# A change to a kernel

A Trainium2 kernel in raw Bass for eight cores. Each change is traced through the code before it is run; then its result is given, and at the end why.

## The inputs

From the reference program:

~~~python
kernel_name = 'mk_recurrent_d2_jaxref_1024_1cded3'
~~~

The reference program's inputs, by name, type and shape, before any split over the cores:

~~~text
L0_attn_x: float32 [8, 2048, 1024]
L0_attn_Wq: float32 [16, 64, 1024]
L0_attn_bq: float32 [16, 64]
L0_attn_Wk: float32 [16, 64, 1024]
L0_attn_bk: float32 [16, 64]
L0_attn_Wv: float32 [16, 64, 1024]
L0_attn_bv: float32 [16, 64]
L0_ffn_w_gate: float32 [2816, 1024]
L0_ffn_w_up: float32 [2816, 1024]
L0_ffn_w_down: float32 [1024, 2816]
L1_attn_norm_w: float32 [1024]
L1_attn_A_w: float32 [1024, 1024]
L1_attn_A_b: float32 [1024]
L1_attn_B_w: float32 [1024, 1024]
L1_attn_C_w: float32 [1024, 1024]
L1_attn_D_w: float32 [1024, 1024]
L1_attn_out_w: float32 [1024, 1024]
L1_attn_out_b: float32 [1024]
L1_ffn_norm_weight: float32 [1024]
L1_ffn_gate_w: float32 [8, 1024]
L1_ffn_w1: float32 [8, 2048, 1024]
L1_ffn_b1: float32 [8, 2048]
L1_ffn_w2: float32 [8, 1024, 2048]
L1_ffn_b2: float32 [8, 1024]
~~~

## The kernel

This version passes the check below. Parts that the changes do not touch are left out, as marked.

~~~python
# ... lines 1 to 3 stand in the diff
import concourse.mybir as mybir
from concourse.bass_types import AP
from concourse.bass_utils import run_bass_kernel_spmd
F32 = mybir.dt.float32
BF16 = mybir.dt.bfloat16
I32 = mybir.dt.int32
I16 = mybir.dt.int16
AF = mybir.ActivationFunctionType
ALU = mybir.AluOpType
AX = mybir.AxisListType
B, S, D = 8, 2048, 1024
NT = S // 128
ND = D // 128
H, HD = 16, 64
NP = H // 2
FFN_I = 2816
NI = FFN_I // 128
MOE_H = 2048
NE = 8
KB = 1024
SBUF_END = 229344
# ... lines 25 to 39 left out
class Prog:
    def __init__(self, which, eng, sems):
        null = _NullEng()
        self.which = which
# ... lines 44 to 53 left out
def run_block(nc, sems, narrative):
    with nc.Block() as block:
        @block.sync
        def _(e):
            narrative(Prog("sync", e, sems))
        @block.gpsimd
        def _(e):
            narrative(Prog("gpsimd", e, sems))
        @block.tensor
        def _(e):
            narrative(Prog("tensor", e, sems))
        @block.vector
        def _(e):
            narrative(Prog("vector", e, sems))
        @block.scalar
        def _(e):
            narrative(Prog("scalar", e, sems))
def alloc_sems(nc, names):
    return {n: nc.semaphore(n).__enter__() for n in names}
SEM_NAMES = ["sx0", "sx1", "sw0", "sw1", "sw2", "sw3", "gw0", "gw1", "gw2",
             "gw3", "gpd", "sac", "sb2", "ted", "ved", "sed", "std0", "std1",
# ... lines 75 to 81 stand in the diff
    def __init__(self, nc, pfx):
        self._nc = nc
        self._pfx = pfx
    def alloc_sbuf_tensor(self, name, shape, dtype, **kw):
        return self._nc.alloc_sbuf_tensor(self._pfx + name, shape, dtype, **kw)
# ... lines 87 to 96 left out
def strided_ap(t, offset, dims):
    b = t[:]
    return AP(b.tensor, b.offset + offset, [list(b.ap[0])] + [list(d) for d in dims])
def done_by(inst, ctr, n=1):
    inst.then_inc(ctr.h, n)
    return (ctr, ctr.bump(n))
def after(eng, *tokens):
    for t in tokens:
        if t is not None:
            eng.wait_ge(t[0].h, t[1])
def make_consts(nc):
    cur = [(nc.sbuf_base + 31) // 32 * 32]
    cs = {}
    def const(name, shape, dtype):
        size = 4 if dtype in (F32, I32) else 2
        for n in shape[1:]:
            size *= n
        cs[name] = nc.alloc_sbuf_tensor_at("k_" + name, shape, dtype, offset=cur[0])
        cur[0] += (size + 31) // 32 * 32
    W8 = NT * NE
    const("ident", [128, 128], BF16)
    const("identf", [128, 128], F32)
    const("negm", [128, 128], BF16)
# ... lines 120 to 126 stand in the diff
    const("nm0", [128, NT], F32)
    const("bst", [128, 4 * 12], F32)
    const("bs1", [128, 12], F32)
    const("rsum", [128, 8], F32)
    const("tri", [128, 128], BF16)
    const("ones", [128, 128], BF16)
    const("b1s", [128, 128], F32)
    const("abs", [128, ND], F32)
    const("nwa", [128, ND], F32)
# ... lines 136 to 152 left out
CAP = 640
NBLK = CAP // 128
SLOTS = NE * CAP
# ... lines 156 to 159 left out
def make_l1(nc, dram, pq, cs, big, pfx="e_"):
    x_h = dram["x1"]
# ... lines 162 to 168 left out
    ident, tri, ones, b1s, abs_ = (cs[n] for n in ("ident", "tri", "ones", "b1s", "abs"))
    nwa, nw2a, gwf, gws, rcs, zcol = (cs[n] for n in ("nwa", "nw2a", "gwf", "gws", "rcs",
                                                      "zcol"))
    mv, bst, rstd, c0, a1, c1, a2, c2, rq = (cs[n] for n in (
        "mv", "bs1", "rstd", "c0", "a1", "c1", "a2", "c2", "rq"))
    nn, sq, rr, lg, pw = (cs[n] for n in ("nn", "sq", "rr", "lg", "pw"))
# ... lines 175 to 177 left out
    def place(name, shape, dtype, off):
        return nc.alloc_sbuf_tensor_at(pfx + name, shape, dtype, offset=off)
# ... lines 180 to 199 left out
    def gate_set(tag, goff, woff):
        gs = {}
# ... lines 202 to 216 left out
    xt2 = [place(f"xt2{i}", [128, D], F32, zTa + i * 4 * KB) for i in range(4)]
# ... lines 218 to 230 left out
    def start(p, bank, fb_free, bufs, k_nw2, k_id, k_pw):
        V, A, T, G, Y = p.ve, p.se, p.te, p.gp, p.sy
        zb, zTt, tb, xr, nw2b = (bufs[n] for n in ("zb", "zTt", "tb", "xr", "nw2b"))
# ... lines 234 to 317 left out
        l1 = L1()
        l1.norm = norm
        l1.rest = lambda k_gu, k_dn, k_xst, k_fill: rest(
            p, k_gu, k_dn, k_xst, k_fill, k_con, k_tri, k_id, k_t, k_tst, k_zst, k_lg)
        return l1
    def rest(p, k_gu, k_dn, k_xst, k_fill, k_con, k_tri, k_id, k_t, k_tst, k_zst, k_lg):
        V, A, T, G, Y = p.ve, p.se, p.te, p.gp, p.sy
# ... lines 325 to 347 left out
        def load_piece():
# ... lines 349 to 365 left out
            piece_tok[k] = done_by(G.dma_start(out=d_, in_=s_), sem, 16)
# ... lines 367 to 370 left out
        def prep_abcd(nk, gs, extra=None):
# ... lines 372 to 405 left out
        k_m = done_by(V.tensor_tensor(msk[:], oh1[:], oh2[:], ALU.add), p.ved)
# ... lines 407 to 454 left out
        k_g = {n: {} for n in "abcd"}
        n_ch = [0]
        k_hT = {}
        carry = {}
        def abcd(nk, gs, meanwhile=None):
# ... lines 460 to 648 left out
        def gate_tile(tc, ks):
# ... lines 650 to 652 left out
            k = done_by(A.activation(g_, g_, AF.Identity, bias=c0[:, tc:tc + 1],
                                     scale=rstd[:, tc:tc + 1]), p.sed)
# ... lines 655 to 692 left out
        def load_x(tc):
            if tc < NT:
                after(Y, k_ab if tc == 0 else None, k_x2f.get(tc - 4))
                k_x2[tc] = done_by(Y.dma_start(
                    out=xt2[tc % 4][:], in_=x_h.ap()[tc * 128:(tc + 1) * 128, :]),
                    p.xts[tc % 4], 16)
        for tc in range(3):
            load_x(tc)
        for tc in range(NT):
# ... lines 702 to 704 left out
            k_n = done_by(A.activation(ot[r][:], xt2[r][:], AF.Identity,
                                       bias=c0[:, tc:tc + 1], scale=rstd[:, tc:tc + 1]),
# ... lines 707 to 722 left out
            k_m = done_by(V.tensor_tensor(ot[r][:], ot[r][:], gy[:, tc * D:(tc + 1) * D],
# ... lines 724 to 733 left out
MAGIC = 4194304.0
def make_l0(nc, dram, pq, psum, cs, big, new_l1, pfx="a_"):
    x_h = dram["x"]
    s0_h = dram["s0"]
    x1_h = dram["x1"]
    wg_h = dram["wg_img"]
    wd_h = dram["wd_img"]
# ... lines 741 to 747 stand in the diff
    xn_at = w_at + 48 * KB
    k_at = xn_at + 16 * KB
    q_at = k_at + 32 * KB
    v_at = q_at + 16 * KB
    zone = v_at + NP * NT * 130 * 2
    wT = place("wT", [128, ND * 3 * D], BF16, w_at)
    xnT = [place(f"xnT{i}", [128, ND * 512], BF16, xn_at + i * 8 * KB) for i in range(2)]
    kT = place("kT", [128, NP * S], BF16, k_at)
    qT = [place(f"qT{i}", [128, NP * 512], BF16, q_at + i * 8 * KB) for i in range(2)]
# ... lines 757 to 760 left out
    xt = place("xt", [128, D], F32, zone + 12 * KB)
# ... lines 762 to 764 left out
    xf = [place(f"xf{i}", [128, D], F32, zone + 4 * i * KB) for i in range(3)] + [xt]
    HW = FFN_I // 2
    qz = zone + 26 * KB
    qb = [place(f"qb{i}", [128, HW], F32, qz + i * HW * 4) for i in range(3)]
    cq = [place(f"cq{i}", [128, HW], BF16, qz + 3 * HW * 4 + i * HW * 2) for i in range(3)]
# ... lines 770 to 776 stand in the diff
    nw2b = place("nw2b", [128, D], F32, w_at + 140 * KB)
    sb = place("sb", [128, D], F32, zone)
    gb = place("gb", [128, D], F32, zone + 4 * KB)
    xr = place("xr", [128, D], F32, zone + 8 * KB)
    zTt = [place(f"zTt{i}", [128, D], BF16, zone + (12 + 2 * i) * KB) for i in range(2)]
    zb = place("zb", [128, D], BF16, zone + 16 * KB)
    tb = place("tb", [128, D], BF16, zone + 18 * KB)
    hqT = place("hqT", [128, FFN_I], BF16, zone + 20 * KB)
    def b3(ap, w):
        return AP(ap.tensor, ap.offset, [list(ap.ap[0]), list(ap.ap[1]), [0, w]])
    def narrative(p):
        V, A, T, G, Y = p.ve, p.se, p.te, p.gp, p.sy
# ... lines 789 to 816 stand in the diff
            V.bn_stats(s6[:, 6:12], buf[:, 512:1024])
            V.drain()
            V.bn_aggr(mv0[:, 2 * i:2 * i + 2], s6)
# ... lines 820 to 826 stand in the diff
            after(V, k)
            k_st[i] = done_by(V.scalar_tensor_tensor(
                nm0[:, i:i + 1], mv0[:, 2 * i:2 * i + 1], -1.0, rs0[:, i:i + 1],
                ALU.mult, ALU.mult), p.ved)
        fb = [0]
        fb_free = {}
        def bank():
            b = 6 + fb[0] % 2
            fb[0] += 1
            after(T, fb_free.get(b))
            return b
        k_xnT = {}
        k_q = {}
        k_k = {}
        k_v = {}
# ... lines 842 to 851 stand in the diff
                              p.sed)
        def turn_tile(i):
# ... lines 854 to 890 stand in the diff
                                xnT[c % 2][:, j * 512:(j + 1) * 512],
                                start=(j == 0), stop=(j == ND - 1))
# ... lines 893 to 900 stand in the diff
                fb_free[b] = k_q[c, hp] = done_by(A.activation(
                    dst[:, hp * 512:(hp + 1) * 512], pq[b], AF.Identity,
                    bias=bqs[:, hp:hp + 1], scale=0.125), p.sed)
            else:
                fb_free[b] = k_k[c, hp] = done_by(A.activation(
                    dst[:, hp * S + c * 512: hp * S + (c + 1) * 512], pq[b], AF.Identity,
                    bias=bks[:, hp:hp + 1], scale=1.0), p.sed)
            yield
# ... lines 909 to 915 stand in the diff
                                start=(j == 0), stop=(j == ND - 1))
                if j % 2 == 1 and j < ND - 1:
                    yield
            k = done_by(inst, p.ted)
            chunk_done[c] = k
            after(V, k, k_bv if (c, t4) == (0, 0) else None)
            src = AP(pq[b].tensor, pq[b].offset,
                     [list(pq[b].ap[0]), [128, 4], [64, 2], [1, 64]])
            bv = strided_ap(bvb, vh * 512, [[128, 4], [64, 2], [1, 64]])
            dst = strided_ap(vsb, vh * 4 * NT * 130 + tc * 130,
                             [[NT * 130, 4], [65, 2], [1, 64]])
# ... lines 927 to 938 stand in the diff
        def step():
            if cur[1] is None:
                if urgent:
                    cur[0], cur[1] = urgent.pop(0)
                elif tasks:
                    cur[0], cur[1] = tasks.pop(0)
                else:
                    return False
            if next(cur[1], "end") == "end":
                done.add(cur[0])
                cur[1] = None
                return step()
            return True
        def need(tags):
            while not all(t in done for t in tags):
                if not step():
                    assert all(t in done for t in tags), tags
        k_row = {}
        k_cfree = {}
        k_qfree = {}
        def quant_v(src_done, sl, w):
            q_, s_ = qb[sl][:, 0:w], sc[sl]
            nb = w // 16
            s_, r_ = s_[:, 0:nb], s_[:, nb:2 * nb]
            r3 = q_.rearrange("p (b w) -> p b w", w=16)
            after(V, src_done, k_qfree.get(sl))
            V.tensor_reduce(s_.rearrange("p (b o) -> p b o", o=1), r3,
                            axis=AX.X, op=ALU.max, apply_absolute_value=True)
            V.drain()
            yield
            V.tensor_scalar(s_, s_, 1.0 / 6.0, 1e-12, ALU.mult, ALU.max)
# ... lines 970 to 994 stand in the diff
            after(G, k)
# ... lines 996 to 1001 stand in the diff
                units.append((dram["wgu"].ap()[w * FFN_I + i * 128: w * FFN_I + (i + 1) * 128, :],
                              D, wg_h.ap()[:, (2 * i + w) * D:(2 * i + w + 1) * D]))
        for d in range(8):
            for c0, cw in ((0, 1024), (1024, 1024), (2048, 768)):
                units.append((dram["wd"].ap()[d * 128:(d + 1) * 128, c0:c0 + cw], cw,
                              wd_h.ap()[:, d * FFN_I + c0: d * FFN_I + c0 + cw]))
        k_img = {}
        def load_unit(u):
            if u < len(units):
                src, w, _ = units[u]
                after(Y, k_qfree.get(u % 3))
                k_row[u] = done_by(Y.dma_start(out=qb[u % 3][:, 0:w], in_=src),
                                   p.wls[u % 3], 16)
        k_wtr = {}
        def turn_unit(u, k):
            _, w, dst = units[u]
            b = bank()
            bk = pq[b].bitcast(BF16)
            after(T, k)
            for j in range(w // 128):
                inst = T.transpose(bk[:, j * 128:(j + 1) * 128],
                                   cq[u % 3][:, j * 128:(j + 1) * 128], ident[:])
                if j == 3:
                    yield
            k_cfree[u % 3] = done_by(inst, p.ted)
            o_ = wst[u % 2][:, 0:w]
            if u % 2:
                after(A, k_cfree[u % 3], k_img.get(u - 2))
                fb_free[b] = k = done_by(A.activation(o_, bk[:, 0:w], AF.Identity, scale=1.0),
                                         p.sed)
            else:
                after(V, k_cfree[u % 3], k_img.get(u - 2))
                fb_free[b] = k = done_by(V.tensor_copy(o_, bk[:, 0:w]), p.ved)
            after(Y, k)
            k_img[u] = done_by(Y.dma_start(out=dst, in_=o_), p.wss[u % 2], 16)
            yield
# ... lines 1038 to 1068 stand in the diff
                try:
                    next(g)
# ... lines 1071 to 1110 stand in the diff
        k_sf = {}
        k_so = {}
        n_so = [0]
        pend_s = []
        loops = [(qt, hp, kc) for qt in range(4) for hp in range(NP)
                 for kc in range(4 * qt + 4)]
        last_of_qt = {qt: max(i for i, l in enumerate(loops) if l[0] == qt)
                      for qt in range(4)}
        def s_half(qt, hp, hf, k):
            b = bank()
            after(T, k)
            for tt in range(2):
                for h in range(2):
                    o0 = (tt * 2 + h) * 65
# ... lines 1125 to 1151 left out
        def av(u):
            qt, hp, kc = loops[u]
            nkc = 4 * qt + 4
            off = max(0, kc - 4 * qt) * 128
            after(T, k_exp[u], k_ev.get("po") if kc == 0 else None)
            for h in range(2):
                o0 = hp * NT * 130 + kc * 130 + h * 65
# ... lines 1159 to 1162 left out
            if kc == nkc - 1:
# ... lines 1164 to 1166 left out
                k_ev["po"] = k = done_by(A.activation(sT[:], psum[0:65, 2048:3072],
                                                      AF.Identity, scale=1.0), p.sed)
                for hf in range(2):
                    urgent.append((("s", qt, hp, hf), s_half(qt, hp, hf, k)))
        k_wg = {}
        slices = [(0, 4), (4, 4), (8, 3), (11, 4), (15, 4), (19, 3)]
        img_next = [0]
# ... lines 1174 to 1187 stand in the diff
            off = max(0, kc - 4 * qt) * 128
            b = 2 * (u % 2)
            if kc == 0:
                tags = [("q", qt, hp)]
                for c in range(qt + 1):
                    tags.append(("k", c, hp))
                    tags += [("v", c, hp // 4, t4) for t4 in range(4)]
                need(tags)
# ... lines 1196 to 1204 left out
            if diag:
                for h in range(2):
                    inst = T.matmul(pq[b + h][:, off:off + 128], ident[:], negm[:],
                                    start=False, stop=True)
            k_qk[u] = qk_last[qt] = done_by(inst, p.ted)
            if kc == nkc - 1:
                qk_hp[qt, hp] = k_qk[u]
            after(A, k_qk[u], k_av.get(u - 3))
            pb = pq[b]
            k_exp[u] = done_by(A.activation(
# ... lines 1215 to 1234 stand in the diff
                if img_next[0] == 4 and hp >= 3 and ("w", 2 * sum(slices[4]) - 1) in done:
                    load_slice(4, qk_hp[3, 2])
                    img_next[0] = 5
                if img_next[0] == 5 and hp >= 6 and ("w", 2 * sum(slices[5]) - 1) in done:
                    load_slice(5, qk_hp[3, 5])
                    img_next[0] = 6
        av(len(loops) - 1)
        quant_steps(10 ** 6 - 1)
# ... lines 1243 to 1246 left out
        k_attn = k_av[len(loops) - 1]
        n_u = len(units)
        after(Y, k_attn, qk_last[3], k_img[n_u - 1], k_img[n_u - 2])
        k_wd = done_by(Y.dma_start(out=wd[:], in_=wd_h.ap()), p.wdl, 16)
        k_s0 = [k_so[n_so[0] - 1], k_so[n_so[0] - 2]]
        k_nw2 = done_by(Y.dma_start(out=nw2b[:],
# ... lines 1253 to 1260 stand in the diff
        k_hq = {}
        k_hT = {}
        k_dn = {}
        k_gu = {}
        k_x1l = {}
        k_sl = {}
        k_x1 = {}
        k_x1f = {}
        k_sg = {}
# ... lines 1270 to 1291 stand in the diff
            after(T, k_xq[t])
            for j in range(ND):
# ... lines 1294 to 1300 stand in the diff
            i0, n = slices[s]
            w = n * 128
            b = 2 * (s % 2)
            hf = s // 3
            after(T, k_xqT[t], k_wg[s] if t == 0 else None)
            for half in range(2):
                after(T, k_h.get((half, s % 2)))
                for j in range(ND):
                    inst = T.matmul(pq[b + half][:, 0:w], xqT[t % 2][:, j * 128:(j + 1) * 128],
                                    strided_ap(wg, (2 * i0 + half) * D + j * 128,
                                               [[2 * D, n], [1, 128]]),
                                    start=(j == 0), stop=(j == ND - 1))
                k = done_by(inst, p.ted)
                if half == 0:
                    after(A, k, k_qfree.get(hf) if s % 3 == 0 else None)
                    o0 = (i0 - 11 * hf) * 128
                    d_ = qb[hf][:, o0:o0 + w]
                    k_h[0, s % 2] = k_s = done_by(A.activation(d_, pq[b][:, 0:w], AF.Silu),
                                                  p.sed)
            k_gu[t] = k
# ... lines 1321 to 1344 stand in the diff
            k_sl[t] = done_by(Y.dma_start(out=sb[:], in_=s0_h.ap()[t * 128:(t + 1) * 128, :]),
                              p.sls, 16)
            after(Y, k_x1f.get(t - 2), k_xst.get(t - 2))
# ... lines 1348 to 1426 stand in the diff
    p.ve.bn_stats(stt[:, 0:6], xtile[:, 0:512])
    p.ve.bn_stats(stt[:, 6:12], xtile[:, 512:1024])
# ... lines 1429 to 1445 left out
    inst = p.se.activation(xn_out, xtile, AF.Identity,
                           bias=stt[:, 12:13], scale=stt[:, 15:16])
    if out2 is not None:
        inst = p.se.activation(out2, xtile, AF.Identity,
                               bias=stt[:, 12:13], scale=stt[:, 15:16])
    return inst
def make_l1_attn(nc, dram, pq, pfx="c_"):
    x_h = dram["x1"]
# ... lines 1454 to 1462 left out
    xt = [nc.alloc_sbuf_tensor(f"xt{i}", [128, D], F32) for i in range(2)]
# ... lines 1464 to 1476 left out
    ident = nc.alloc_sbuf_tensor("ident_s", [128, 128], BF16)
    stats = nc.alloc_sbuf_tensor("stats", [128, 32], F32)
# ... lines 1479 to 1485 left out
    def narrative(p):
        p.gp.dma_start(out=ident[:], in_=id_h.ap()).then_inc(p.gpd.h, 16)
# ... lines 1488 to 1505 left out
        for (dst, row) in ((nwb, nwr), (obb, obr)):
            for vh in range(2):
# ... lines 1508 to 1515 left out
                p.se.activation(dst[:, vh * 512:(vh + 1) * 512], bank[:],
                                AF.Identity, scale=1.0).then_inc(p.sed.h, 1)
# ... lines 1518 to 1526 left out
        for i in range(NT):
# ... lines 1528 to 1538 left out
            _emit_layernorm(p, xn1t[sl][:], xt[sl][:], stt).then_inc(p.sed.h, 1)
# ... lines 1540 to 1566 left out
            p.se.activation(xn2b[sl][:], tmp[:], AF.Identity,
                            scale=stt[:, 2:3]).then_inc(p.sed.h, 1)
# ... lines 1569 to 1594 left out
        for nk in range(ND):
# ... lines 1596 to 1608 left out
            for w in range(4):
                for ch in range(4):
# ... lines 1611 to 1628 left out
                    elif w == 1:
                        p.se.activation(gb_[:, ch * 512:(ch + 1) * 512], bank[:],
                                        AF.Identity, scale=1.0).then_inc(p.sed.h, 1)
# ... lines 1632 to 1703 left out
def make_l1_ffn(nc, dram, pq, pfx="d_"):
    x_h = dram["x1"]
# ... lines 1706 to 1717 left out
    xt = [nc.alloc_sbuf_tensor(f"xt{i}", [128, D], F32) for i in range(2)]
    tmp = nc.alloc_sbuf_tensor("tmp", [128, D], F32)
    tb = [nc.alloc_sbuf_tensor(f"tb{i}", [128, D], BF16) for i in range(2)]
# ... lines 1721 to 1726 left out
    b1s = nc.alloc_sbuf_tensor("b1s", [128, 128], F32)
# ... lines 1728 to 1732 left out
    ident = nc.alloc_sbuf_tensor("ident_s", [128, 128], BF16)
    stats = nc.alloc_sbuf_tensor("stats", [128, 32], F32)
# ... lines 1735 to 1742 left out
    def narrative(p):
        p.gp.dma_start(out=ident[:], in_=id_h.ap()).then_inc(p.gpd.h, 16)
# ... lines 1745 to 1762 left out
        for vh in range(2):
# ... lines 1764 to 1769 left out
            p.se.activation(nwb[:, vh * 512:(vh + 1) * 512], bank[:],
                            AF.Identity, scale=1.0).then_inc(p.sed.h, 1)
# ... lines 1772 to 1777 left out
        for i in range(NT):
# ... lines 1779 to 1811 left out
            p.se.activation(tb[sl][:], tmp[:], AF.Identity,
                            scale=stt[:, 2:3]).then_inc(p.sed.h, 1)
# ... lines 1814 to 1833 left out
        for tc in range(NT):
# ... lines 1835 to 1846 left out
            p.se.activation(gl[:, tc * NE:(tc + 1) * NE], bank[:, 0:NE],
                            AF.Identity, scale=1.0).then_inc(p.sed.h, 1)
# ... lines 1849 to 1888 left out
        for e in range(NE):
# ... lines 1890 to 1917 left out
            for vh in range(2):
# ... lines 1919 to 1923 left out
                p.se.activation(b2b[:, vh * 512:(vh + 1) * 512], bank[:],
                                AF.Identity, scale=1.0).then_inc(p.sed.h, 1)
# ... lines 1926 to 2057 left out
    dram = {}
    for n, sh in _EXT_INPUTS:
        dram[n] = nc.dram_tensor(n, sh, F32, kind="ExternalInput")
    for n, sh in _INTERNALS:
        dram[n] = nc.dram_tensor(n, sh, F32, kind="Internal")
    for n, sh in _INTERNALS_BF:
        dram[n] = nc.dram_tensor(n, sh, BF16, kind="Internal")
    dram["out"] = nc.dram_tensor("out", [S, D], F32, kind="ExternalOutput")
    psum = nc.alloc_psum_tensor("psum", [128, 4096], F32)
    pq = [psum[:, 512 * i:512 * (i + 1)] for i in range(8)]
# ... lines 2068 to 2073 left out
    cs, big = make_consts(nc)
# ... lines 2075 to 2077 left out
        l1, k_gu, k_dn, k_xst, k_fill = layer0(p)
# ... lines 2079 to 2094 left out
    bk = np.asarray(inputs["L0_attn_bk"], dtype=np.float32).reshape(H * HD)
# ... lines 2096 to 2160 left out
~~~

## The check

Each version is built for the chip and then run in the instruction-level simulator with its race detector on. The run must end, and the outputs must be finite and agree with the reference within bounds. A version can fail by a data race, a semaphore race, a deadlock, NaN or inf, wrong values, a read of memory that it has not written, or a refusal by the build. The simulator fills memory that was never written with NaN and refuses most reads of bytes that still belong to an earlier tile. The race detector takes semaphore waits and drains, with what follows from them, as order. Queue order serves between TensorE's matmuls and transposes, except in the row-tile case below; on another engine it does not order a compute instruction's write after an earlier compute instruction's read, whatever the distance. It also counts as data races, when nothing orders them, two engines on one PSUM bank and 32-partition quadrant, reads included; two matmuls from different row tiles of one tiling mode into one bank and quadrant; and two Pool instructions in which different Q7 cores both read or both write the same 16 partitions, the cores being counted from each operand's start partition. A wait on an engine's compute instruction covers its earlier compute instructions. Most reads of SBUF or PSUM bytes last written under another tensor's name are refused, padding included.

## Change 1, to the kernel above

~~~diff
--- before.py
+++ after.py
@@ -1,3 +1,4 @@
+import itertools
 import numpy as np
 import ml_dtypes
 import concourse.bass as bass
@@ -75,7 +76,7 @@
              "stx0", "stx1", "pod", "scs", "zfs", "lxc", "bvs", "xls", "sls",
              "wdl", "tls", "zls", "zst", "tst", "tris", "obrs", "ows"]
 SEM_GROUPS = {"rings": 8, "wfs": 3, "xts": 8, "xrs": 3, "b2s": 2, "oss": 2, "gas": 4,
-              "fin": 4, "wqs": 6, "lxs": 5, "lxg": 4, "wls": 3, "wss": 2, "sos": 2, "wgs": 6,
+              "fin": 4, "wqs": 10, "lxs": 5, "lxg": 4, "wls": 3, "wss": 2, "sos": 2, "wgs": 6,
               "x1l": 2, "x1w": 2}
 SEM_NAMES += [f"{g}{i}" for g, n in SEM_GROUPS.items() for i in range(n)]
 class _NSWrap:
@@ -120,7 +121,6 @@
     const("bqs", [128, ND], F32)
     const("bks", [128, ND], F32)
     const("mv0", [128, 2 * NT], F32)
-    const("ckb", [128, 1], F32)
     const("ve0", [128, NT], F32)
     const("pw", [128, 4], F32)
     const("rs0", [128, NT], F32)
@@ -741,7 +741,7 @@
     def place(name, shape, dtype, off):
         return nc.alloc_sbuf_tensor_at(pfx + name, shape, dtype, offset=off)
     ident, identf, negm = cs["ident"], cs["identf"], cs["negm"]
-    ckb, ve0, pw = cs["ckb"], cs["ve0"], cs["pw"]
+    ve0, pw = cs["ve0"], cs["pw"]
     bqs, bks = cs["bqs"], cs["bks"]
     mv0, rs0, nm0, bst, rsum = cs["mv0"], cs["rs0"], cs["nm0"], cs["bst"], cs["rsum"]
     w_at = big
@@ -770,7 +770,9 @@
     sz = qz + 18 * HW
     sc = [place(f"sc{i}", [128, 2 * (HW // 16)], F32, sz + i * 704) for i in range(3)]
     xqT = [place(f"xqT{i}", [128, D], BF16, sz + 3 * 704 + i * 2 * KB) for i in range(2)]
-    assert sz + 3 * 704 + 4 * KB <= SBUF_END, sz + 3 * 704 + 4 * KB
+    xt2 = place("xt2", [128, D], F32, sz + 3 * 704)
+    zt = place("zt", [128, 512], BF16, sz + 3 * 704 + 4 * KB)
+    assert sz + 3 * 704 + 5 * KB <= SBUF_END, sz + 3 * 704 + 5 * KB
     wg = place("wg", [128, 2 * NI * D], BF16, w_at)
     wd = place("wd", [128, 8 * FFN_I], BF16, w_at + 88 * KB)
     x1t = [place(f"x1t{i}", [128, D], F32, w_at + (132 + 4 * i) * KB) for i in range(2)]
@@ -789,28 +791,40 @@
         for t, h in ((ident, "ident"), (negm, "negm")):
             k_id = done_by(G.dma_start(out=t[:], in_=dram[h].ap()), p.gpd, 16)
         k_w = {}
-        for i, (n, col) in enumerate((("q0", 0), ("k0", D), ("v0", 2 * D), ("q1", 512),
-                                      ("k1", D + 512), ("v1", 2 * D + 512))):
-            k_w[n] = done_by(G.dma_start(
-                out=wT[:].rearrange("p (j c) -> p j c", j=ND)[:, :, col:col + 512],
+        pieces = [("q", 0, 0, 256), ("k", 0, D, 256), ("v", 0, 2 * D, 512),
+                  ("q", 1, 256, 256), ("k", 1, D + 256, 256),
+                  ("q", 2, 512, 256), ("k", 2, D + 512, 256), ("v", 1, 2 * D + 512, 512),
+                  ("q", 3, 768, 256), ("k", 3, D + 768, 256)]
+        for i, (n, g, col, w) in enumerate(pieces):
+            k_w[n, g] = done_by(G.dma_start(
+                out=wT[:].rearrange("p (j c) -> p j c", j=ND)[:, :, col:col + w],
                 in_=dram["wqkvT"].ap().rearrange("(j p) c -> p j c", p=128)
-                [:, :, col:col + 512]), p.wqs[i], 16)
-            if n == "v0":
+                [:, :, col:col + w]), p.wqs[i], 16)
+            if (n, g) == ("v", 0):
                 k_bv = done_by(G.dma_start(
                     out=bvb[:], in_=dram["bv_row"].ap().partition_broadcast(128)),
                     p.bvs, 16)
         k_ld = {}
+        k_xf = {}
+        def x_buf(i):
+            return i if i < 4 else 3 + (i + 1) % 2
+        def load_x(i):
+            n = x_buf(i)
+            if i >= 5:
+                after(Y, k_xf[i - 2])
+            k_ld[i] = done_by(Y.dma_start(out=(xf + [xt2])[n][:],
+                                          in_=x_h.ap()[i * 128:(i + 1) * 128, :]), p.lxs[n], 16)
         for i in range(4):
-            k_ld[i] = done_by(Y.dma_start(out=xf[i][:], in_=x_h.ap()[i * 128:(i + 1) * 128, :]),
-                              p.lxs[i], 16)
+            load_x(i)
         for t, h in ((bqs, "bq_act"), (bks, "bk_act"), (identf, "ident")):
             k_con = done_by(Y.dma_start(out=t[:], in_=dram[h].ap()), p.lxc, 16)
+        load_x(4)
         k_one = done_by(V.memset(strided_ap(vsb, 64, [[65, 2 * NP * NT], [1, 1]]), 1.0), p.ved)
         V.memset(pw[:, 0:3], -0.5)
-        V.memset(pw[:, 3:4], 0.5)
-        k_ckb = done_by(V.memset(ckb[:], 1.2 * MAGIC), p.ved)
+        k_pw = done_by(V.memset(pw[:, 3:4], 0.5), p.ved)
         k_st = {}
-        def bn(i, buf):
+        def bn(i):
+            buf = (xf + [xt2])[x_buf(i)]
             after(V, k_ld[i])
             s6 = bst[:, (i % 4) * 12:(i % 4) * 12 + 12]
             V.bn_stats(s6[:, 0:6], buf[:, 0:512])
@@ -820,7 +834,7 @@
             V.drain()
             k = done_by(V.tensor_scalar(ve0[:, i:i + 1], mv0[:, 2 * i + 1:2 * i + 2], 1e-5,
                                         None, ALU.add), p.ved)
-            after(G, k, k_ckb)
+            after(G, k, k_pw)
             k = done_by(G.tensor_tensor(rs0[:, i:i + 1], ve0[:, i:i + 1], pw[:, 0:1],
                                         ALU.pow), p.pod)
             yield
@@ -842,10 +856,10 @@
         k_qk = {}
         qk_last = {}
         k_tr = {}
-        k_xf = {}
         chunk_done = {}
         done = set()
-        def norm_tile(i, buf):
+        def norm_tile(i):
+            buf = (xf + [xt2])[x_buf(i)]
             after(A, k_ld[i], k_st[i], k_tr.get(i - 2))
             k_xf[i] = done_by(A.activation(xnb[i % 2][:], buf[:], AF.Identity,
                                            bias=nm0[:, i:i + 1], scale=rs0[:, i:i + 1]),
@@ -854,37 +868,24 @@
             c = i // 4
             b = bank()
             bk = pq[b].bitcast(BF16)
+            assert c < 2 or all(tag in done for tag, _ in chunk_tasks(c - 2))
             after(T, k_xf[i], k_id if i == 0 else None)
             for j in range(ND):
                 inst = T.transpose(bk[:, j * 128:(j + 1) * 128],
                                    xnb[i % 2][:, j * 128:(j + 1) * 128], ident[:])
+                if j == 3:
+                    yield
             k_tr[i] = done_by(inst, p.ted)
             after(V, k_tr[i], chunk_done.get(c - 2))
             fb_free[b] = k_xnT[c] = done_by(V.tensor_copy(
                 strided_ap(xnT[c % 2], (i % 4) * 128, [[512, ND], [1, 128]]),
                 bk.rearrange("p (j c) -> p j c", j=ND)), p.ved)
-        def load_xt(i):
-            after(Y, k_xf[i - 1])
-            k_ld[i] = done_by(Y.dma_start(out=xt[:], in_=x_h.ap()[i * 128:(i + 1) * 128, :]),
-                              p.lxs[4], 16)
-        def norm_chunk(c):
-            for i in range(4 * c, 4 * c + 4):
-                load_xt(i)
-                yield
-                g = bn(i, xt)
-                next(g)
-                yield
-                yield
-                next(g, None)
-                norm_tile(i, xt)
-                yield
-                yield
-                turn_tile(i)
-                yield
+            yield
         def qk_group(which, c, hp):
             b = bank()
+            assert c == 0 or all(("x", i) in done for i in range(4 * c, 4 * c + 4))
             base, dst = (0, qT[c % 2]) if which == "q" else (D, kT)
-            after(T, k_w[which + str(hp // 4)], k_xnT[c])
+            after(T, k_w[which, hp // 2], k_xnT[c])
             for j in range(ND):
                 inst = T.matmul(pq[b], wT[:, j * 3 * D + base + hp * 128:
                                           j * 3 * D + base + hp * 128 + 128],
@@ -893,8 +894,7 @@
                 if j % 2 == 1 and j < ND - 1:
                     yield
             k = done_by(inst, p.ted)
-            if hp == NP - 1:
-                chunk_done[c] = k
+            chunk_done[c] = k
             after(A, k, k_con)
             if which == "q":
                 after(A, qk_last.get(c - 2))
@@ -909,7 +909,8 @@
         def v_group(c, vh, t4):
             tc = 4 * c + t4
             b = bank()
-            after(T, k_w["v" + str(vh)], k_xnT[c])
+            assert c == 0 or all(("x", i) in done for i in range(4 * c, 4 * c + 4))
+            after(T, k_w["v", vh], k_xnT[c])
             for j in range(ND):
                 inst = T.matmul(pq[b], xnT[c % 2][:, j * 512 + t4 * 128: j * 512 + t4 * 128 + 128],
                                 wT[:, j * 3 * D + 2 * D + vh * 512: j * 3 * D + 2 * D + vh * 512 + 512],
@@ -927,12 +928,14 @@
             fb_free[b] = k_v[c, vh] = done_by(V.tensor_tensor(dst, src, bv, ALU.add), p.ved)
             yield
         def chunk_tasks(c):
-            for half in range(2):
-                for w in "qk":
-                    for hp in range(4 * half, 4 * half + 4):
+            def qk(*hps):
+                for hp in hps:
+                    for w in "qk":
                         yield (w, c, hp), qk_group(w, c, hp)
+            def v(vh):
                 for t4 in range(4):
-                    yield ("v", c, half, t4), v_group(c, half, t4)
+                    yield ("v", c, vh, t4), v_group(c, vh, t4)
+            return itertools.chain(qk(0), v(0), qk(1, 2, 3), v(1), qk(4, 5, 6, 7))
         urgent = []
         tasks = []
         cur = [None, None]
@@ -970,25 +973,17 @@
             V.drain()
             V.reciprocal(r_, s_)
             V.drain()
-            yield
             return done_by(V.tensor_tensor(r3, r3, b3(r_, 16), ALU.mult), p.ved)
-        def quant_c(k, sl, w, on_scalar):
-            q_, c_ = qb[sl][:, 0:w], cq[sl][:, 0:w]
-            if on_scalar:
-                after(A, k, k_cfree.get(sl))
-                k = done_by(A.activation(c_, q_, AF.Square, scale=831.9), p.sed)
-                after(A, k)
-                return done_by(A.activation(c_, c_, AF.Identity, bias=ckb[:], scale=1.0), p.sed)
-            after(V, k, k_cfree.get(sl))
-            hi = q_.bitcast(I16)
-            hi = AP(hi.tensor, hi.offset + 1, [list(hi.ap[0]), [2, w]])
-            V.tensor_scalar(c_.bitcast(I16), hi, 0x7F80, None, ALU.bitwise_and)
-            V.drain()
-            return done_by(V.tensor_scalar(c_, c_, 1.0, 1.5 * MAGIC, ALU.max, ALU.mult), p.ved)
+        def quant_c(k, sl, w):
+            after(A, k, k_cfree.get(sl))
+            return done_by(A.activation(cq[sl][:, 0:w], qb[sl][:, 0:w], AF.Abs, scale=MAGIC),
+                           p.sed)
         def quant_g(k, sl, w):
             q_, c_, s_ = qb[sl][:, 0:w], cq[sl][:, 0:w], sc[sl][:, 0:w // 16]
             r3 = q_.rearrange("p (b w) -> p b w", w=16)
             after(V, k)
+            V.tensor_scalar(c_, c_, 1.5 * MAGIC, None, ALU.max)
+            V.drain()
             k = done_by(V.tensor_tensor(q_, q_, c_, ALU.add), p.ved)
             after(G, k)
             k = done_by(G.tensor_tensor(q_, q_, c_, ALU.subtract), p.pod)
@@ -996,6 +991,17 @@
             k_qfree[sl] = k = done_by(G.tensor_tensor(
                 c_.rearrange("p (b w) -> p b w", w=16), r3, b3(s_, 16), ALU.mult), p.pod)
             return k
+        k_xq = {}
+        def x_load(t):
+            if t < NT:
+                after(Y, k_qfree.get(2))
+                k_ld[t] = done_by(Y.dma_start(out=qb[2][:, 0:D],
+                                              in_=x_h.ap()[t * 128:(t + 1) * 128, :]),
+                                  p.xls, 16)
+        def x_norm(t):
+            after(A, k_ld[t])
+            k_xf[t] = done_by(A.activation(qb[2][:, 0:D], qb[2][:, 0:D], AF.Identity,
+                                           bias=nm0[:, t:t + 1], scale=rs0[:, t:t + 1]), p.sed)
         units = []
         for i in range(NI):
             for w in range(2):
@@ -1038,31 +1044,42 @@
         def quant_units():
             load_unit(0)
             load_unit(1)
-            k_c = {}
             k_m = {}
             for u in range(len(units) + 1):
-                g = iter(())
                 if u < len(units):
                     w = units[u][1]
                     g = quant_v(k_row[u], u % 3, w)
                     next(g)
-                    yield
-                    next(g)
-                if u >= 1:
-                    k_m[u - 1] = quant_g(k_c[u - 1], (u - 1) % 3, units[u - 1][1])
-                load_unit(u + 2)
-                if u >= 2:
-                    urgent.append((("w", u - 2), turn_unit(u - 2, k_m[u - 2])))
                 yield
                 if u < len(units):
                     k = finish(g)
-                    yield
+                yield
+                load_unit(u + 2)
+                yield
+                if u >= 1:
+                    urgent.append((("w", u - 1), turn_unit(u - 1, k_m[u - 1])))
+                if u < len(units):
                     if u >= 3:
                         need([("w", u - 3)])
-                    k_c[u] = quant_c(k, u % 3, w, on_scalar=(u % 3 != 0))
-                    yield
-            u = len(units) - 1
-            urgent.append((("w", u), turn_unit(u, k_m[u])))
+                    k = quant_c(k, u % 3, w)
+                yield
+                if u < len(units):
+                    k_m[u] = quant_g(k, u % 3, w)
+                yield
+            x_load(0)
+            yield
+            yield
+            x_norm(0)
+            yield
+            g = quant_v(k_xf[0], 2, D)
+            next(g)
+            yield
+            k = finish(g)
+            yield
+            k = quant_c(k, 2, D)
+            yield
+            k_xq[0] = quant_g(k, 2, D)
+            x_load(1)
             yield
         def finish(g):
             while True:
@@ -1071,40 +1088,51 @@
                 except StopIteration as e:
                     return e.value
         quant = quant_units()
-        q_total = len(units) * 4 + 2
+        q_total = len(units) * 5 + 13
         q_done = [0]
         def quant_steps(n):
             while q_done[0] < n:
                 q_done[0] += 1
                 if next(quant, "end") == "end":
                     q_done[0] = 10 ** 6
-        gs = [bn(i, xf[i]) for i in range(4)]
-        for i in range(4):
-            next(gs[i])
+        gs = [bn(i) for i in range(4)]
+        for i in range(5):
+            if i < 4:
+                next(gs[i])
             if i:
                 next(gs[i - 1], None)
-                norm_tile(i - 1, xf[i - 1])
-                turn_tile(i - 1)
-        next(gs[3], None)
-        norm_tile(3, xf[3])
-        turn_tile(3)
+                norm_tile(i - 1)
+                for _ in turn_tile(i - 1):
+                    pass
         after(T, k_con)
-        first = list(chunk_tasks(0))
-        for n, (tag, t) in enumerate(first[:12]):
-            tasks.append((tag, t))
-            need([tag])
-            quant_steps(n)
-        tasks.extend(first[12:])
-        for c in range(1, 4):
-            tasks.append((("n", c), norm_chunk(c)))
+        load_x(5)
+        for c in range(4):
             tasks.extend(chunk_tasks(c))
-        k_zero = done_by(G.memset(xqT[0][:], 0.0), p.pod)
-        after(Y, k_zero)
-        z_ = xqT[0][:]
-        k_fill = done_by(Y.dma_start(
-            out=dram["xs"].ap().rearrange("(p r) d -> p r d", p=128),
-            in_=AP(z_.tensor, z_.offset, [list(z_.ap[0]), [0, SLOTS // 128], [1, D]])),
-            p.zfs, 16)
+        need([t[0] for t in tasks[:6]])
+        aux = {}
+        gn = {}
+        def x_event(u, what, i):
+            aux.setdefault(u, []).append((what, i))
+        for c, u0, gap, a1_, a2_ in ((1, 1, 5, 2, 4), (2, 36, 8, 3, 6), (3, 100, 10, 4, 8)):
+            for n in range(4):
+                i, u = 4 * c + n, u0 + gap * n
+                if i > 5:
+                    x_event(u - gap - gap // 2 + 4, "load", i)
+                x_event(u, "stats", i)
+                x_event(u + a1_, "norm", i)
+                x_event(u + a2_, "turn", i)
+        def aux_steps(u):
+            for what, i in aux.get(u, ()):
+                if what == "load":
+                    load_x(i)
+                elif what == "stats":
+                    gn[i] = bn(i)
+                    next(gn[i])
+                elif what == "norm":
+                    next(gn[i], None)
+                    norm_tile(i)
+                else:
+                    urgent.append((("x", i), turn_tile(i)))
         k_exp = {}
         k_av = {}
         k_ev = {}
@@ -1174,14 +1202,19 @@
         def load_slice(s, k_room):
             i0, n = slices[s]
             us = [u for u in range(2 * i0, 2 * (i0 + n))]
-            after(Y, k_room, k_img[us[-1]], k_img[us[-2]])
-            k_wg[s] = done_by(Y.dma_start(
+            after(A, k_room, k_img[us[-1]], k_img[us[-2]])
+            k_wg[s] = done_by(A.dma_start(
                 out=wg[:, 2 * i0 * D: 2 * (i0 + n) * D],
                 in_=wg_h.ap()[:, 2 * i0 * D: 2 * (i0 + n) * D]), p.wgs[s], 16)
         qk_hp = {}
-        q0_ = 12
+        rate = (3.0, 1.5, 1.0, 1.0)
+        cost = []
+        for qt, hp, kc in loops:
+            w = (512 - max(0, kc - 4 * qt) * 128) / 512
+            cost.append(max(0.2 + 0.86 * w + 0.45 * rate[qt] * (hp < 5 or qt < 3),
+                            0.2 + 0.82 * w + 0.12 * rate[qt] + 0.35))
+        total = sum(cost) * 0.95
         spent = 0.0
-        total = sum(512 - max(0, kc - 4 * qt) * 128 for qt, hp, kc in loops)
         credit = 0.0
         for u, (qt, hp, kc) in enumerate(loops):
             nkc = 4 * qt + 4
@@ -1215,20 +1248,17 @@
                 strided_ap(es[u % 3], off, [[512, 2], [1, 512 - off]]),
                 AP(pb.tensor, pb.offset + off, [list(pb.ap[0]), [512, 2], [1, 512 - off]]),
                 AF.Exp), p.sed)
-            left = last_of_qt[qt] - u + 1
-            open_ = sum(1 for t in tasks if t[0][1] <= qt + 1) * 4
-            credit += open_ / left if qt < 3 else 0.0
+            aux_steps(u)
+            credit += rate[qt]
             n = int(credit)
             credit -= n
-            for _ in range(max(n, 1)):
+            for _ in range(n + min(2, 2 * len(urgent))):
                 step()
-            if urgent:
-                step()
-            spent += 512 - off
-            quant_steps(int(q0_ + (q_total - q0_) * min(1.0, spent / (total * 0.97))))
+            spent += cost[u]
+            quant_steps(int(q_total * min(1.0, spent / total)))
             if u >= 1:
                 av(u - 1)
-            if qt == 3 and ("v", 3, 1, 3) in done:
+            if ("k", 3, NP - 1) in done:
                 while img_next[0] < 4 and ("w", 2 * sum(slices[img_next[0]]) - 1) in done:
                     load_slice(img_next[0], chunk_done[3])
                     img_next[0] += 1
@@ -1253,8 +1283,7 @@
                                     in_=dram["normw2_row"].ap().partition_broadcast(128)),
                         p.lxc, 16)
         k_zone = k_s0 + [k_img[n_u - 1], k_img[n_u - 2], k_ev["po"], k_sf[0]]
-        l1 = new_l1(p, bank, fb_free, dict(zb=zb, zTt=zTt, tb=tb, xr=xr, nw2b=nw2b), k_nw2, k_id, k_ckb)
-        k_xq = {}
+        l1 = new_l1(p, bank, fb_free, dict(zb=zb, zTt=zTt, tb=tb, xr=xr, nw2b=nw2b), k_nw2, k_id, k_pw)
         k_xqT = {}
         k_g = {}
         k_h = {}
@@ -1270,22 +1299,6 @@
         k_gs = {}
         k_xst = {}
         k_sbf = {}
-        def drive(g):
-            try:
-                next(g)
-            except StopIteration as e:
-                return e.value
-            return None
-        def x_load(t):
-            if t < NT:
-                after(Y, k_qfree.get(2))
-                k_ld[t] = done_by(Y.dma_start(out=qb[2][:, 0:D],
-                                              in_=x_h.ap()[t * 128:(t + 1) * 128, :]),
-                                  p.xls, 16)
-        def x_norm(t):
-            after(A, k_ld[t])
-            k_xf[t] = done_by(A.activation(qb[2][:, 0:D], qb[2][:, 0:D], AF.Identity,
-                                           bias=nm0[:, t:t + 1], scale=rs0[:, t:t + 1]), p.sed)
         def x_turn(t):
             b = bank()
             bk = pq[b].bitcast(BF16)
@@ -1294,7 +1307,7 @@
                 inst = T.transpose(bk[:, j * 128:(j + 1) * 128],
                                    cq[2][:, j * 128:(j + 1) * 128], ident[:])
             k_cfree[2] = done_by(inst, p.ted)
-            after(A, k_cfree[2], k_gu.get(t - 2), k_fill if t == 0 else None)
+            after(A, k_cfree[2], k_gu.get(t - 2))
             fb_free[b] = k_xqT[t] = done_by(A.activation(xqT[t % 2][:], bk, AF.Identity,
                                                          scale=1.0), p.sed)
         def gate_up(t, s):
@@ -1321,24 +1334,23 @@
             after(V, k, k_s)
             k_h[1, s % 2] = k_g[hf] = done_by(V.tensor_tensor(d_, pq[b + 1][:, 0:w], d_,
                                                               ALU.mult), p.ved)
-        def h_turn(t, part):
-            b = bank()
-            bk = pq[b].bitcast(BF16)
-            c0, n = ((0, 8), (8, 3), (11, 8), (19, 3))[part]
-            hf = part // 2
-            if t == 0 and part == 0:
+        def h_turn(t, hf):
+            after(T, k_hq[t, hf])
+            if t == 0 and hf == 0:
                 after(A, *k_zone)
-            after(T, k_hq[t, hf])
-            for c in range(n):
-                o0 = (c0 + c - 11 * hf) * 128
-                inst = T.transpose(bk[:, c * 128:(c + 1) * 128], cq[hf][:, o0:o0 + 128],
-                                   ident[:])
-            k_cfree[hf] = k = done_by(inst, p.ted)
-            after(A, k, k_dn.get(t - 1))
-            fb_free[b] = k_hT[t] = done_by(A.activation(
-                hqT[:, c0 * 128:(c0 + n) * 128], bk[:, 0:n * 128], AF.Identity, scale=1.0),
-                p.sed)
-        def down_loads(t):
+            for c0, n in ((11 * hf, 8), (11 * hf + 8, 3)):
+                b = bank()
+                bk = pq[b].bitcast(BF16)
+                for c in range(n):
+                    o0 = (c0 + c - 11 * hf) * 128
+                    inst = T.transpose(bk[:, c * 128:(c + 1) * 128], cq[hf][:, o0:o0 + 128],
+                                       ident[:])
+                k_cfree[hf] = k = done_by(inst, p.ted)
+                after(A, k, k_dn.get(t - 1))
+                fb_free[b] = k_hT[t] = done_by(A.activation(
+                    hqT[:, c0 * 128:(c0 + n) * 128], bk[:, 0:n * 128], AF.Identity, scale=1.0),
+                    p.sed)
+        def tail_loads(t):
             after(Y, k_sbf.get(t - 1))
             if t == 0:
                 after(Y, *k_zone)
@@ -1348,79 +1360,98 @@
             k_x1l[t] = done_by(Y.dma_start(out=x1t[t % 2][:],
                                            in_=x_h.ap()[t * 128:(t + 1) * 128, :]),
                                p.x1l[t % 2], 16)
-        def down(t):
+        def down(t, half):
             after(T, k_hT[t], k_wd if t == 0 else None, k_gs.get(t - 1))
-            for half in range(2):
-                for c in range(NI):
-                    inst = T.matmul(pq[4 + half], hqT[:, c * 128:(c + 1) * 128],
-                                    strided_ap(wd, half * 4 * FFN_I + c * 128,
-                                               [[FFN_I, 4], [1, 128]]),
-                                    start=(c == 0), stop=(c == NI - 1))
+            for c in range(NI):
+                inst = T.matmul(pq[4 + half], hqT[:, c * 128:(c + 1) * 128],
+                                strided_ap(wd, half * 4 * FFN_I + c * 128,
+                                           [[FFN_I, 4], [1, 128]]),
+                                start=(c == 0), stop=(c == NI - 1))
             k_dn[t] = done_by(inst, p.ted)
-            after(A, k_dn[t], k_sg.get(t - 1))
-            k_gs[t] = done_by(A.activation(gb[:], psum[:, 2048:3072], AF.Silu), p.sed)
+        def residual(t):
             after(V, k_gs[t], k_sl[t])
             k_sbf[t] = k = done_by(V.tensor_tensor(gb[:], gb[:], sb[:], ALU.mult), p.ved)
             after(G, k, k_x1l[t])
             k_sg[t] = k_x1[t] = done_by(G.tensor_tensor(x1t[t % 2][:], x1t[t % 2][:], gb[:],
                                                         ALU.add), p.pod)
+        def x1_store(t):
             after(Y, k_x1[t])
             k_xst[t] = done_by(Y.dma_start(out=x1_h.ap()[t * 128:(t + 1) * 128, :],
                                            in_=x1t[t % 2][:]), p.x1w[t % 2], 16)
-        x_load(0)
-        x_norm(0)
-        k_xq[0] = quant_g(quant_c(finish(quant_v(k_xf[0], 2, D)), 2, D, False), 2, D)
-        x_load(1)
+        k_zero = done_by(G.memset(zt[:], 0.0), p.pod)
+        ZP = 8
+        zr = SLOTS // 128 // ZP
+        def zero_piece(i):
+            if not 0 <= i < ZP:
+                return None
+            after(Y, k_zero)
+            z_ = zt[:]
+            return done_by(Y.dma_start(
+                out=dram["xs"].ap().rearrange("(p r) d -> p r d", p=128)
+                [:, i * zr:(i + 1) * zr, :],
+                in_=AP(z_.tensor, z_.offset, [list(z_.ap[0]), [0, 2 * zr], [1, 512]])),
+                p.zfs, 16)
         x_turn(0)
+        k_c = {}
+        k_fill = None
         for t in range(NT + 2):
             live, prev, more = t < NT, 0 <= t - 1 < NT, t + 1 < NT
-            nrm = iter(())
-            if 0 <= t - 2 < NT:
-                nrm = l1.norm(t - 2, x1t[t % 2], k_x1, k_x1f)
+            done_ = 0 <= t - 2 < NT
+            nrm = l1.norm(t - 2, x1t[t % 2], k_x1, k_x1f) if done_ else iter(())
+            if done_:
+                after(A, k_dn[t - 2], k_sg.get(t - 3))
+                k_gs[t - 2] = done_by(A.activation(gb[:], psum[:, 2048:3072], AF.Silu), p.sed)
             if more:
                 x_norm(t + 1)
+            if prev:
+                k_hq[t - 1, 1] = quant_g(k_c[1], 1, HW)
+            if done_:
+                residual(t - 2)
+            if prev:
+                tail_loads(t - 1)
+            if done_:
+                x1_store(t - 2)
             if live:
                 gate_up(t, 0)
             if prev:
                 h_turn(t - 1, 0)
+            if more:
+                k = finish(quant_v(k_xf[t + 1], 2, D))
+            if live:
+                gate_up(t, 1)
+            if more:
+                k = quant_c(k, 2, D)
+            if live:
+                gate_up(t, 2)
+            if prev:
                 h_turn(t - 1, 1)
             if more:
-                qx = quant_v(k_xf[t + 1], 2, D)
-                next(qx)
-            if live:
-                gate_up(t, 1)
-            next(nrm, None)
-            if more:
-                kc = quant_c(finish(qx), 2, D, True)
-            if live:
-                gate_up(t, 2)
-            if more:
-                k_xq[t + 1] = quant_g(kc, 2, D)
+                k_xq[t + 1] = quant_g(k, 2, D)
                 x_load(t + 2)
+            k_fill = zero_piece(t - 2) or k_fill
             next(nrm, None)
             if live:
-                q0 = quant_v(k_g[0], 0, HW)
-                next(q0)
                 gate_up(t, 3)
-                kc0 = quant_c(finish(q0), 0, HW, True)
+            if live:
+                k = finish(quant_v(k_g[0], 0, HW))
                 gate_up(t, 4)
-                k_hq[t, 0] = quant_g(kc0, 0, HW)
-            if prev:
-                down_loads(t - 1)
+                k = quant_c(k, 0, HW)
             next(nrm, None)
             if live:
+                k_hq[t, 0] = quant_g(k, 0, HW)
                 gate_up(t, 5)
             if more:
                 x_turn(t + 1)
+            next(nrm, None)
             if prev:
-                h_turn(t - 1, 2)
-                h_turn(t - 1, 3)
+                down(t - 1, 0)
             if live:
-                k_hq[t, 1] = quant_g(quant_c(finish(quant_v(k_g[1], 1, HW)), 1, HW, True), 1, HW)
+                k = finish(quant_v(k_g[1], 1, HW))
+            next(nrm, None)
             if prev:
-                down(t - 1)
-            for _ in nrm:
-                pass
+                down(t - 1, 1)
+            if live:
+                k_c[1] = quant_c(k, 1, HW)
         return l1, k_gu[NT - 1], k_dn[NT - 1], k_xst, k_fill
     return narrative
 def _emit_layernorm(p, xn_out, xtile, stt, eps=1e-5, out2=None):
~~~

### Trace

1. Hunks in order.
 - `itertools` is imported and `wqs` grows from 6 to 10 semaphores. Const `ckb` goes.
 - `xt2` (4 KiB) is placed at `sz + 3*704`, over `xqT[0]` and `xqT[1]`. `zt` (1 KiB) is placed behind it.
 - The weight load becomes ten pieces keyed `(n, g)`.
 - `load_x`/`x_buf` ring x tiles over five buffers and `lxs`.
 - `turn_tile` becomes a generator, and `norm_chunk` is replaced by the `aux` events.
 - `chunk_tasks` is reordered, and `chunk_done` is set by every group.
 - The quantiser uses `AF.Abs` plus a Vector `max`. `quant_units` has a new cadence and includes x tile 0.
 - `load_slice` moves from Y to A and loses its `qt == 3` guard.
 - The FFN loop is reordered (`residual`, `tail_loads`, split `down`). The `xs` zero fill comes from `zt` in eight pieces.

2. Space. From `big`: zone +147968, qz +174592, sz +199936, +2112 = 202048, +5 KiB = 207168. The bound 229344 leaves `big` at most 22176. The consts at lines 136 to 152 are left out, so the total cannot be formed. Growth is 1024 bytes less the 32 of `ckb`.

3. Weights. Pieces of 256 columns hold two head pairs, so `k_w[which, hp // 2]` has g 0..3 for both q and k, and v has 0 and 1. Ten pieces use `wqs[0..9]`, each once. `k_pw` is the Vector token after both `pw` memsets and covers the earlier one.

4. x ring. `x_buf` gives 4→4, 5→3, 6→4, 15→3. `load_x(5)` waits on `k_xf[3]` and `load_x(6)` on `k_xf[4]`, each the previous user of that buffer. The Vector reads are covered because `norm_tile` waits on `k_st[i]`. Are those tokens recorded in time? Load 6 is at u=8 and norm 4 at u=3. Load 7 is at 13 and norm 5 at 8. Load 10 is at 44 and norm 8 at 39. Load 15 is at 119 and norm 13 at 114. All exist. `xnb` reuse: norm 6 at u=13 wants `k_tr[4]`, whose turn was pushed at u=5.

5. Is `xqT` over `xt2` a hazard? `xqT` is first written in `x_turn(0)`, after attention. A waits there on `k_cfree[2]`, a TensorE token behind the wait on `k_xf[14]`. The loaded tile, the Vector read and the A read of `xt2` are all ordered before it. `xqT` is fully written under its own name before any matmul reads it.

6. Can the asserts on `("x", i)` fire? A group takes 4 steps and a chunk 96. The first `need` spends 25. By u=20, credit 63 gives 88, below the 97th step that starts chunk 1. Turn 7 is pushed at 20, and 5 steps there pop it. Chunk 2 starts near step 193; at u=66, when turn 11 is pushed, about 173 steps are spent. Chunk 3 starts near 289; at u=138 about 259 plus the surplus of urgent steps. That surplus appears only when a group has three steps left at a push, two steps each time, so roughly 15 to 20. The margin is thin but positive.
 The `turn_tile` assert wants chunk c-2 emitted. Chunk 0 is forced by u=28 and chunk 1 by u=88, while turns begin at 42 and 108.

7. `load_slice(4, qk_hp[3, 2])` without `qt == 3`: could it run in qt 2 and miss the key? It needs `("k", 3, 7)` done, about step 385. At u=191 the base is 313, so a surplus near 72 would be required. The estimate by then is about 35. `s_half` is partly left out, so this is not exact. `load_slice` on A waits only on tokens created earlier in one common program order, so no cycle arises. Slices 0..3 cover 60 KiB of `wT`/`xnT`, freed by `chunk_done[3]`, which is the last group once `("k",3,7)` is done. Slice 4 (60 to 76 KiB) touches kT head pairs 0..2, and slice 5 head pairs 3..5, matching `qk_hp[3,2]` and `qk_hp[3,5]`.

8. Quantiser values. MAGIC is 2^22. For |q| below 1.5, c is 1.5·2^22 and the spacing is 0.5. In [2,4), c lies in [2^23, 2^24) with spacing 1; from 4 upward it is 2. Does bf16 rounding at a binade edge hurt? With c exactly 2^23, |q| is within [1.996, 2.008], and either spacing gives 2. The same holds at 4. c is a multiple of a large power of two, so ties go to even as before. The values agree with the exponent-mask form.

9. Quantiser order. A writes `cq` after `k_cfree`. V waits for A, does the max in place, drains, then adds. G waits for V. `load_unit(u+2)` waits on `k_qfree` of slot (u-1)%3, recorded in trip u-1. Turn u-3 is forced by `need`. For x tile 0, slot 2 was last used by unit 65. Its turn is pushed in trip 66, and `quant_c(k, 2, D)` comes about 16 quant steps later, around 16 loop trips with at least one task step each and two more while urgent is non-empty. Turn 65 needs two or three steps, so its token is recorded. Yields: 69·5 + 7 = 352, matching `q_total` of 353 with the end call.

10. FFN loop, t=0. `x_turn(0)` uses `k_xq[0]`. `x_norm(1)` uses the load emitted in `quant_units`. cq[2] is rewritten after `x_turn(0)`. At t=1, `quant_g(k_c[1])` sets `k_qfree[1]` before `gate_up(1,3)` overwrites qb[1]. `h_turn(0,0)` waits on `k_zone`. At t=2, Silu reads banks 4 and 5 after `k_dn[0]`, and `down(1,0)` waits on `k_gs[0]`. `residual(0)` sets `k_sbf[0]` before `tail_loads(1)` waits on it. `k_x1[0]` exists before the first `next(nrm)`. `h_turn` waits on `k_dn.get(t - 1)`, now the second half's token from the trip before. At t=17 only the Silu, `residual(15)`, its store and norm run.

11. The norm generator formerly got three `next` calls and a drain; now it gets four. Its body is left out. Four segments would match the old shape, but the printed lines do not confirm it.

12. Zero fill. `zr` is 40 // 8 = 5. The destination is [128, 5, 1024] and the source [128, 10, 512] with step 0. Both hold 5120 elements per partition. The Trainium skill lets a DMA source repeat and states no equal-shape rule for a copy. Pieces 0..7 run at t=2..9. The last token is 128 on `zfs`, so all eight are covered and no partial count is waited on. `zt` is memset by G, and Y waits on `k_zero`. `x_turn` rightly loses its wait on the fill, since `xqT` is no longer the source.

13. Weighing. No certain race, stale read or value error was found. Residual risks are a build-side objection to the unequal DMA shapes or to space, a Python assert or key miss from the step pacing, and a fifth norm segment. The riskiest new access is `xqT` over `xt2`, closed by `after(A, k_cfree[2], k_gu.get(t - 2))`. The forecast is a pass.

Verdict before the run: it passes the check (chance of passing: 77 in 100).

### Result

The version passed the check. It also gave the right result on a Trainium2 chip.

## Why change 1 passed

A near version failed with a data race:

~~~text
RaceCondition: Single-core race (core 0)
WRITE(a_wg_192) without proper synchronization with prior op READ(a_wT_157) which is PE instruction #2599, but this WRITE is only synchronized with PE instructions through #2598. The current op is SDMA packets on HWDGE queue of Activation (qActDynamicHW) engines 0,1,2,3,4,5,6,7,8,9,10,11,12,13,14,15 (#0 on engine 0).
Prior Instruction I-6640 :  PE Matmult out=[dt.float32@psum_set+3072:[[4096, 128], [1, 512]]] in=[dt.bfloat16@a_xnT1_159_set:[[4096, 128], [1, 512]], dt.bfloat16@a_wT_157_set+512:[[24576, 128], [1, 128]]] start_tensor_calc=True stop_tensor_calc=False tile_size=(128, 128) tile_position=(0, 0) 
[cut]
~~~

From that version to this one:

~~~diff
--- before.py
+++ after.py
@@ -1259,5 +1259,5 @@
             if u >= 1:
                 av(u - 1)
-            if qt == 3 and ("v", 3, 1, 3) in done:
+            if ("k", 3, NP - 1) in done:
                 while img_next[0] < 4 and ("w", 2 * sum(slices[img_next[0]]) - 1) in done:
                     load_slice(img_next[0], chunk_done[3])
~~~

The easiest place to break is the first load of `wg` over `wT`. `load_slice(img_next[0], chunk_done[3])` waits for whichever chunk 3 group was finished last, since `chunk_done[c] = k` now runs in every group. That token covers all reads of `wT` only once no chunk 3 group remains. The new order ends with `qk(4, 5, 6, 7)`, so the last tag is `("k", 3, 7)`, and `if ("k", 3, NP - 1) in done:` tests exactly that.

The near version kept `if qt == 3 and ("v", 3, 1, 3) in done:`. In the new order `v(1)` comes before `qk(4, 5, 6, 7)`. The message names a bf16 matmul with `start_tensor_calc=True`, `a_xnT1_159_set` and `a_wT_157_set+512`. Offset 512 is j = 0, q, hp = 4, and xnT1 fits chunk 3: this is the first matmul of `("q", 3, 4)`. The wait reached PE #2598 and the read was #2599. Slice 0 writes elements 0 to 8191 of the same bytes.

In the kernel before the change that test was sound, because the v groups of the second half were the last tasks of the chunk. The deciding rule is the checker's: a wait on an engine's compute instruction covers that instruction and its earlier compute instructions, not later ones. The message shows it; the group order comes from the code.

The trace in hindsight. The forecast was right. Step 7 decided it: "which is the last group once `("k",3,7)` is done", with slices 0 to 3 covering 60 KiB. It did not name the stale `("v", 3, 1, 3)` test as the hazard this line removes, and it left out that slice 4 also covers the last 4 KiB of `xnT`.

Steps 6 and 7 rested on guessed surplus steps (15 to 20, near 35) with `s_half` partly left out; step 11 rested on the unseen norm body; step 2 lacked the full constant total.

The pass settles, for this build, the space, the pacing asserts and key lookup, and acceptance of the unequal DMA shapes. The number of norm segments remains unprinted.

To carry over. When tasks are reordered and a "last finished" token frees a buffer, check that the test guarding the overwrite names the task that is last in the new order, so that no later reader can still be issued.
